# Masked cross-attention and rank-summed linear layer, each layer-normed with a residual

A Trainium2 kernel in Tile, and a series of changes to it. Each change is traced through the code, then its result is given.

The kernel walks 64 tiles of 128 rows: `attention` loads a tile into `xpool`, normalises and transposes it, forms masked scores against one batch's memory, and adds the softmax readout in place. `add_factors` streams the eight factor matrices through `fpool` in 16 steps and sums them into the resident tile `w`. `feed_forward` trails `attention` by `AHEAD` tiles, normalises the held tile again, multiplies it by `w` in PSUM, adds bias and residual, and stores it through the GpSimd DMA queue. TensorE does the matmuls and transposes, VectorE and GpSimd the arithmetic, and ScalarE the exponentials and the copies of transposes out of PSUM. Tile derives all semaphores from the tile accesses and hands a slot on when every accessor of its earlier tile has finished.

## The reference

~~~python
import numpy as np
import jax
import jax.numpy as jnp
def _softmax(x, axis=-1):
    return jax.nn.softmax(x, axis=axis)
def _gelu(x):
    return jax.nn.gelu(x, approximate=True)
def _silu(x):
    return jax.nn.silu(x)
def _sigmoid(x):
    return jax.nn.sigmoid(x)
def _layernorm(x, axis=-1, eps=1e-05):
    m = jnp.mean(x, axis=axis, keepdims=True)
    v = jnp.var(x, axis=axis, keepdims=True)
    return (x - m) / jnp.sqrt(v + eps)
def _scatter_add(tgt, idx, src, axis=0):
    return tgt.at[idx].add(src)
def _segment_sum(src, seg, n):
    return jax.ops.segment_sum(src, seg, n)
kernel_name = 'mk_xattn_ffn_d1_seqx_r2_b63e39'
def setup_inputs(seed: int=0):
    np.random.seed(seed)
    _w = jnp.asarray
    def _rec_inputs():
        import jax
        import jax.numpy as jnp
        _rk = jax.random.key(seed)
        x = -0.000125 + 0.9999 * jax.random.normal(jax.random.fold_in(_rk, 1), (8, 1024, 1024), jnp.float32)
        _lenS = 1024 - jax.random.randint(jax.random.fold_in(_rk, 7), (8,), 0, max(1, 1024 // 4) + 1, jnp.int32)
        _lenS2 = 64 - jax.random.randint(jax.random.fold_in(_rk, 8), (8,), 0, max(1, 64 // 4) + 1, jnp.int32)
        _ctx_2048P = jax.random.normal(jax.random.fold_in(_rk, 11), (8, 16, 1024), jnp.float32)
        _ctx_2048c = jax.random.dirichlet(jax.random.fold_in(_rk, 511), 0.3 * jnp.ones((16,), jnp.float32), (8, 64))
        _ctx_2048t = jnp.einsum('bsk,bkd->bsd', _ctx_2048c, _ctx_2048P)
        _ctx_2048t = _ctx_2048t * jax.lax.rsqrt(jnp.mean(jnp.square(_ctx_2048t)) + 1e-12) * 0.953939
        ctx_2048 = -0.000514642 + 1.00011 * (_ctx_2048t + 0.3 * jax.random.normal(jax.random.fold_in(_rk, 611), (8, 64, 1024), jnp.float32))
        _validS = jnp.arange(1024)[None, :] < _lenS[:, None]
        _validS2 = jnp.arange(64)[None, :] < _lenS2[:, None]
        _causal = jnp.tril(jnp.ones((1024, 1024), dtype=bool))
        mask_BxS2_bk0 = jnp.logical_not(jnp.broadcast_to(_validS2[:, :], (8, 64)))
        return (x, ctx_2048, mask_BxS2_bk0)
    x, ctx_2048, mask_BxS2_bk0 = _rec_inputs()
    def _L0_xattn_setup():
        import jax, jax.numpy as jnp
        import numpy as np
        key = jax.random.key(seed)
        k1, k2, k3 = jax.random.split(key, 3)
        B, S, D, M = (8, 1024, 1024, 128)
        hidden_states = jax.random.normal(k1, (B, S, D), dtype=jnp.float32)
        memory_tokens = jax.random.normal(k2, (B, M, D), dtype=jnp.float32)
        memory_mask = jax.random.randint(k3, (B, M), 0, 2).astype(jnp.bool_)
        return {'hidden_states': hidden_states, 'memory_tokens': memory_tokens, 'memory_mask': memory_mask}
    _L0_xattn_all = _L0_xattn_setup()
    _L0_xattn_in = {k: v for k, v in _L0_xattn_all.items() if k in ()}
    del _L0_xattn_all
    def _L0_ffn_setup():
        import math
        import jax, jax.numpy as jnp
        import numpy as np
        DIM = 1024
        RANK = 8
        B, T = (4, 2048)
        def _orthogonal(key, n):
            a = jax.random.normal(key, (n, n), dtype=jnp.float32)
            q, r = jnp.linalg.qr(a)
            q = q * jnp.sign(jnp.diagonal(r))[None, :]
            return q
        key = jax.random.key(seed)
        kx, kf = jax.random.split(key)
        x = jax.random.normal(kx, (B, T, DIM), dtype=jnp.float32)
        fkeys = jax.random.split(kf, RANK)
        factors = jnp.stack([_orthogonal(fkeys[r], DIM) * (r + 1) ** (-0.5) for r in range(RANK)])
        bias = jnp.zeros((DIM,), dtype=jnp.float32)
        return {'x': x, 'factors': factors, 'bias': bias}
    _L0_ffn_all = _L0_ffn_setup()
    _L0_ffn_in = {k: v for k, v in _L0_ffn_all.items() if k in ('factors', 'bias')}
    del _L0_ffn_all
    return {'x': x, 'ctx_2048': ctx_2048, 'mask_BxS2_bk0': mask_BxS2_bk0, 'L0_ffn_factors': _L0_ffn_in['factors'], 'L0_ffn_bias': _L0_ffn_in['bias']}
def reference(x, ctx_2048, mask_BxS2_bk0, L0_ffn_factors, L0_ffn_bias):
    import jax
    import jax.numpy as jnp
    def _L0_xattn_ref(hidden_states, memory_tokens, memory_mask):
        import jax, jax.numpy as jnp
        import numpy as np
        B, S, D = hidden_states.shape
        scale = 1.0 / jnp.sqrt(jnp.asarray(D, hidden_states.dtype))
        scores = jnp.einsum('bsd,bmd->bsm', hidden_states, memory_tokens) * scale
        neg_inf = jnp.asarray(-1e+30, scores.dtype)
        scores = jnp.where(memory_mask[:, None, :], scores, neg_inf)
        attn = jax.nn.softmax(scores, axis=-1)
        readout = jnp.einsum('bsm,bmd->bsd', attn, memory_tokens)
        valid_b = jnp.any(memory_mask, axis=-1)
        out = jnp.where(valid_b[:, None, None], readout, jnp.zeros_like(readout))
        return out
    def _L0_ffn_ref(x, factors, bias):
        import math
        import jax, jax.numpy as jnp
        import numpy as np
        DIM = 1024
        RANK = 8
        B, T = (4, 2048)
        def _orthogonal(key, n):
            a = jax.random.normal(key, (n, n), dtype=jnp.float32)
            q, r = jnp.linalg.qr(a)
            q = q * jnp.sign(jnp.diagonal(r))[None, :]
            return q
        rank = factors.shape[0]
        mixed = jnp.einsum('btd,rde->bte', x, factors)
        mixed = mixed / math.sqrt(rank) + bias
        return mixed
    x = x + _L0_xattn_ref(_layernorm(x, axis=-1), ctx_2048, mask_BxS2_bk0)
    x = x + _L0_ffn_ref(_layernorm(x, axis=-1), L0_ffn_factors, L0_ffn_bias)
    return x
_drawn_inputs = setup_inputs
def setup_inputs(seed=0):
    import zlib
    import numpy as np
    out = dict(_drawn_inputs(seed))
    spreads = {'L0_ffn_bias': (0.0, 0.1)}
    factors = {}
    for name, (base, spread) in spreads.items():
        noise = np.random.default_rng([zlib.crc32(name.encode()), seed]).standard_normal(out[name].shape)
        drawn = base * np.exp(spread * noise) if base else spread * noise
        out[name] = jnp.asarray(drawn.astype(out[name].dtype))
    for name, factor in factors.items():
        out[name] = (out[name] * factor).astype(out[name].dtype)
    return out
~~~

## The kernel

This version passes the check below.

~~~python
import math
from contextlib import ExitStack
import concourse.bass as bass
import concourse.tile as tile
from concourse import mybir
from concourse.bass import ts
from concourse.masks import make_identity
from concourse._compat import with_exitstack
F32 = mybir.dt.float32
AF = mybir.ActivationFunctionType
ALU = mybir.AluOpType
AX = mybir.AxisListType
EPS = 1e-5
NEG = 1e30
AHEAD = 14
@with_exitstack
def kernel_body(
    ctx: ExitStack,
    tc: tile.TileContext,
    x: bass.AP,
    mem: bass.AP,
    mask: bass.AP,
    factors: bass.AP,
    bias: bass.AP,
    out: bass.AP,
):
    nc = tc.nc
    P = 128
    B, S, D = x.shape
    M = mem.shape[1]
    R = factors.shape[0]
    NK = D // P
    NH = D // 512
    NT = B * S // P
    TPB = S // P
    RH = R // 2
    SCALE = 1.0 / math.sqrt(D)
    ISR = 1.0 / math.sqrt(R)
    xf = x.flatten_outer_dims()
    of = out.flatten_outer_dims()
    const = ctx.enter_context(tc.tile_pool(name="const", bufs=1))
    xpool = ctx.enter_context(tc.tile_pool(name="xpool", bufs=AHEAD + 6))
    fpool = ctx.enter_context(tc.tile_pool(name="fpool", bufs=3))
    work = ctx.enter_context(tc.tile_pool(name="work", bufs=2))
    small = ctx.enter_context(tc.tile_pool(name="small", bufs=4))
    ps_t = ctx.enter_context(tc.tile_pool(name="ps_t", bufs=2, space=bass.MemoryType.PSUM))
    ps_s = ctx.enter_context(tc.tile_pool(name="ps_s", bufs=2, space=bass.MemoryType.PSUM))
    ps_m = ctx.enter_context(tc.tile_pool(name="ps_m", bufs=4, space=bass.MemoryType.PSUM))
    ident = const.tile([P, P], F32, name="ident")
    make_identity(nc, ident)
    neghalf = const.tile([P, 1], F32, name="neghalf")
    nc.gpsimd.memset(neghalf, -0.5)
    mask_raw = const.tile([P, B, M], mask.dtype, name="mask_raw")
    nc.scalar.dma_start(
        mask_raw.rearrange("p b m -> p (b m)"),
        mask.rearrange("b m -> (b m)").partition_broadcast(P),
    )
    maskf = const.tile([P, B, M], F32, name="maskf")
    nc.vector.tensor_copy(maskf, mask_raw)
    valid = const.tile([P, B], F32, name="valid")
    nc.vector.tensor_reduce(valid, maskf, AX.X, ALU.max)
    nc.vector.tensor_scalar(maskf, maskf, NEG, -NEG, ALU.mult, ALU.add)
    bias_bc = const.tile([P, D], F32, name="bias_bc")
    nc.scalar.dma_start(bias_bc, bias.partition_broadcast(P))
    w = const.tile([P, NK, D], F32, name="w")
    fview = factors.rearrange("r (k p) e -> k p r e", p=P)
    def add_factors(step: int):
        k, half = divmod(step, 2)
        f = fpool.tile([P, RH, D], F32, tag="f", name=f"f_{step}")
        nc.sync.dma_start(f, fview[k, :, half * RH : (half + 1) * RH, :])
        if half == 0:
            nc.vector.tensor_add(w[:, k, :], f[:, 0, :], f[:, 1, :])
            for r in range(2, RH):
                nc.vector.tensor_add(w[:, k, :], w[:, k, :], f[:, r, :])
        else:
            for r in range(1, RH):
                nc.gpsimd.tensor_add(f[:, 0, :], f[:, 0, :], f[:, r, :])
            nc.vector.tensor_add(w[:, k, :], w[:, k, :], f[:, 0, :])
    def load_memory(b: int):
        m = work.tile([M, D], F32, tag="mem", name=f"mem_{b}")
        nc.scalar.dma_start(m, mem[b])
        pt = ps_t.tile([P, NK, M], F32, tag="tp", name=f"pmem_{b}")
        for k in range(NK):
            nc.tensor.transpose(pt[:, k, :], m[:, ts(k, P)], ident[:M, :M])
        mT = work.tile([P, NK, M], F32, tag="memT", name=f"memT_{b}")
        nc.scalar.copy(mT, pt)
        return m, mT
    def normed_transposed(src, name: str):
        stats = small.tile([P, NH, 6], F32, tag="stats", name=f"st_{name}")
        for n in range(NH):
            nc.vector.bn_stats(stats[:, n, :], src[:, ts(n, 512)])
        mv = small.tile([P, 2], F32, tag="mv", name=f"mv_{name}")
        nc.vector.bn_aggr(mv, stats)
        rstd = small.tile([P, 1], F32, tag="rstd", name=f"rs_{name}")
        nc.gpsimd.tensor_scalar_add(rstd, mv[:, 1:2], EPS)
        nc.gpsimd.tensor_tensor(rstd, rstd, neghalf, ALU.pow)
        h = work.tile([P, D], F32, tag="h", name=f"h_{name}")
        nc.vector.tensor_scalar(h, src, mv[:, 0:1], rstd, ALU.subtract, ALU.mult)
        hT = work.tile([P, NK, P], F32, tag="hT", name=f"hT_{name}", bufs=3)
        for g in range(NK // 4):
            pt = ps_t.tile([P, 4, P], F32, tag="tp", name=f"pt_{name}_{g}")
            for j in range(4):
                nc.tensor.transpose(pt[:, j, :], h[:, ts(4 * g + j, P)], ident)
            nc.scalar.copy(hT[:, 4 * g : 4 * g + 4, :], pt)
        return hT
    def attention(i: int, m, mT):
        b = i // TPB
        xt = xpool.tile([P, D], F32, tag="x", name=f"x_{i}")
        nc.sync.dma_start(xt, xf[ts(i, P), :])
        hT = normed_transposed(xt, f"a{i}")
        sc = ps_s.tile([P, M], F32, tag="s", name=f"sc_{i}")
        for k in range(NK):
            nc.tensor.matmul(sc, hT[:, k, :], mT[:, k, :], start=(k == 0), stop=(k == NK - 1))
        s = small.tile([P, M], F32, tag="sm", name=f"sm_{i}")
        nc.vector.scalar_tensor_tensor(s, sc, SCALE, maskf[:, b, :], ALU.mult, ALU.add)
        nmax = small.tile([P, 1], F32, tag="nmax", name=f"nmax_{i}")
        nc.vector.tensor_reduce(nmax, s, AX.X, ALU.max, negate=True)
        e = small.tile([P, M], F32, tag="e", name=f"e_{i}")
        den = small.tile([P, 1], F32, tag="den", name=f"den_{i}")
        nc.scalar.activation(e, s, AF.Exp, bias=nmax, accum_out=den)
        rden = small.tile([P, 1], F32, tag="rden", name=f"rden_{i}")
        nc.vector.reciprocal(rden, den)
        nc.vector.tensor_mul(rden, rden, valid[:, b : b + 1])
        pe = ps_s.tile([M, P], F32, tag="s", name=f"pe_{i}")
        nc.tensor.transpose(pe, e, ident)
        eT = small.tile([M, P], F32, tag="eT", name=f"eT_{i}")
        nc.scalar.copy(eT, pe)
        for n in range(NH):
            ro = ps_m.tile([P, 512], F32, tag="mm", name=f"ro_{i}_{n}")
            nc.tensor.matmul(ro, eT, m[:, ts(n, 512)], start=True, stop=True)
            nc.vector.scalar_tensor_tensor(
                xt[:, ts(n, 512)], ro, rden, xt[:, ts(n, 512)], ALU.mult, ALU.add
            )
        return xt
    def feed_forward(i: int, xt):
        hT = normed_transposed(xt, f"f{i}")
        nc.gpsimd.tensor_add(xt, xt, bias_bc)
        acc = [ps_m.tile([P, 512], F32, tag="mm", name=f"y_{i}_{n}") for n in range(NH)]
        for k in range(NK):
            for n in range(NH):
                nc.tensor.matmul(
                    acc[n], hT[:, k, :], w[:, k, ts(n, 512)], start=(k == 0), stop=(k == NK - 1)
                )
        for n in range(NH):
            nc.vector.scalar_tensor_tensor(
                xt[:, ts(n, 512)], acc[n], ISR, xt[:, ts(n, 512)], ALU.mult, ALU.add
            )
        nc.gpsimd.dma_start(of[ts(i, P), :], xt)
    NSTEP = 2 * NK
    done = 0
    held = {}
    m = mT = None
    for i in range(NT + AHEAD):
        if i < NT:
            if i % TPB == 0:
                m, mT = load_memory(i // TPB)
            held[i] = attention(i, m, mT)
        upto = NSTEP if i + 1 >= AHEAD else min(NSTEP, i + 1)
        while done < upto:
            add_factors(done)
            done += 1
        if i >= AHEAD:
            feed_forward(i - AHEAD, held.pop(i - AHEAD))
_INS = ["x", "ctx_2048", "mask_BxS2_bk0", "L0_ffn_factors", "L0_ffn_bias"]
_OUTS = [((8, 1024, 1024), "float32")]
def kernel(**inputs):
    import numpy as _np
    import concourse.bacc as _bacc
    import concourse.tile as _tile
    from concourse import mybir as _mybir
    from concourse.bass_utils import run_bass_kernel_spmd as _run
    nc = _bacc.Bacc("TRN2", target_bir_lowering=False, num_devices=1)
    arrays, args = {}, []
    for name in _INS:
        a = _np.ascontiguousarray(inputs[name])
        arrays[f"in_{name}_dram"] = a
        args.append(nc.dram_tensor(f"in_{name}_dram", a.shape, _mybir.dt.from_np(a.dtype), kind="ExternalInput").ap())
    for i, (shape, dtype) in enumerate(_OUTS):
        dt = _mybir.dt.from_np(_np.dtype(dtype))
        args.append(nc.dram_tensor(f"out_{i}_dram", shape, dt, kind="ExternalOutput").ap())
    with _tile.TileContext(nc) as tc:
        kernel_body(tc, *args)
    r = _run(nc, [arrays], core_ids=[0])
    got = tuple(r.results[0][f"out_{i}_dram"] for i in range(len(_OUTS)))
    return got[0]
~~~

## The check

Each version is built for the chip and then run in the instruction-level simulator with its race detector on. The run must end, and the outputs must be finite and agree with the reference within bounds. A version can fail by a data race (a PSUM bank conflict among them), a semaphore race, a deadlock, NaN or inf, wrong values, a read of memory that it has not written, or a refusal by the build. The simulator fills memory that was never written with NaN and refuses most reads of bytes that still belong to an earlier tile. Tile gives a tile its slot at its first write; tiles of one tag take their slots in the order in which the code first writes them, while other ready work may be reordered; a deadlock over slots is found when the kernel is built.

## Change 1, to the kernel above

~~~diff
--- before.py
+++ after.py
@@ -12,7 +12,7 @@
 AX = mybir.AxisListType
 EPS = 1e-5
 NEG = 1e30
-AHEAD = 14
+AHEAD = 10
 @with_exitstack
 def kernel_body(
     ctx: ExitStack,
~~~

The change lowers `AHEAD` from 14 to 10, which shortens the lag of `feed_forward` behind `attention` and shrinks `xpool` from 20 slots to 16. Two things are to be checked: whether all `NSTEP` calls of `add_factors` are traced before the first `feed_forward` reads `w`, and whether the slots of `xpool` cover every `xt` that `held` keeps live.

`NSTEP` is 16. While `i + 1` is below 10, `upto` is `i + 1`, so iterations 0 to 8 trace nine steps, one each. At `i` = 9 the test `i + 1 >= AHEAD` sets `upto` to 16, and the `while` loop traces the other seven. `if i >= AHEAD` first holds at `i` = 10. Every slice `w[:, k, :]` has received both halves in code before a matmul of `feed_forward` names it, and Tile makes that matmul wait for the adds.

Once `attention(i, m, mT)` is traced, `held` keeps tiles `i` − 10 to `i`, eleven tiles, against `AHEAD + 6` = 16 slots. Tile `i` takes the slot of tile `i` − 16. The last reader of that tile is `nc.gpsimd.dma_start(of[ts(i, P), :], xt)`, traced in iteration `i` − 6. The new load waits only on work six iterations earlier in the code, and that work reads nothing of the new tile, so no circle can form. The loop ends at `i` = 73, where tile 63 is popped and `held` is empty.

Verdict: it passes the check.

Result: the version passed the check.

## Change 2, to the kernel above

~~~diff
--- before.py
+++ after.py
@@ -39,8 +39,8 @@
     xf = x.flatten_outer_dims()
     of = out.flatten_outer_dims()
     const = ctx.enter_context(tc.tile_pool(name="const", bufs=1))
-    xpool = ctx.enter_context(tc.tile_pool(name="xpool", bufs=AHEAD + 6))
-    fpool = ctx.enter_context(tc.tile_pool(name="fpool", bufs=3))
+    xpool = ctx.enter_context(tc.tile_pool(name="xpool", bufs=AHEAD + 4))
+    fpool = ctx.enter_context(tc.tile_pool(name="fpool", bufs=2))
     work = ctx.enter_context(tc.tile_pool(name="work", bufs=2))
     small = ctx.enter_context(tc.tile_pool(name="small", bufs=4))
     ps_t = ctx.enter_context(tc.tile_pool(name="ps_t", bufs=2, space=bass.MemoryType.PSUM))
~~~

The change cuts `xpool` from `AHEAD + 6` slots to `AHEAD + 4` and `fpool` from three slots to two. Two things are to be checked: whether each `x` tile can get a slot while `held` keeps the earlier ones for `feed_forward`, and whether each `f` tile is released after its last add, so that the step two later can load into its slot.

With `AHEAD` = 14, `xpool` has 18 slots. After `attention` in iteration `i`, `held` keeps tiles `i` − 14 to `i`, which is 15 tiles. Tile `i` takes the slot of tile `i` − 18, whose last reader is `nc.gpsimd.dma_start(of[ts(i, P), :], xt)` in iteration `i` − 4. That store depends only on earlier code, so the load of tile `i` waits for it without a circle, and Tile holds the load until the store has completed.

`fpool` now holds two tiles of 4 × 1024 fp32, 16 KiB each. Step `s` takes the slot of step `s` − 2, which has the same `half`. For `half` 0 the accessors of `f` are its load and three VectorE adds into `w[:, k, :]`. For `half` 1 they are the load, three GpSimd adds into `f[:, 0, :]` and one VectorE add from it. All of them stand inside one call of `add_factors`, and nothing keeps `f` afterwards. Step `s` − 2 is therefore fully traced before the load of step `s`, and its release needs nothing from step `s` or later.

Verdict: it passes the check.

Result: the version passed the check.

## Change 3, on top of change 2

~~~diff
--- before.py
+++ after.py
@@ -12,7 +12,7 @@
 AX = mybir.AxisListType
 EPS = 1e-5
 NEG = 1e30
-AHEAD = 14
+AHEAD = 10
 @with_exitstack
 def kernel_body(
     ctx: ExitStack,
@@ -39,7 +39,7 @@
     xf = x.flatten_outer_dims()
     of = out.flatten_outer_dims()
     const = ctx.enter_context(tc.tile_pool(name="const", bufs=1))
-    xpool = ctx.enter_context(tc.tile_pool(name="xpool", bufs=AHEAD + 4))
+    xpool = ctx.enter_context(tc.tile_pool(name="xpool", bufs=AHEAD + 5))
     fpool = ctx.enter_context(tc.tile_pool(name="fpool", bufs=2))
     work = ctx.enter_context(tc.tile_pool(name="work", bufs=2))
     small = ctx.enter_context(tc.tile_pool(name="small", bufs=4))
@@ -96,7 +96,7 @@
         nc.gpsimd.tensor_tensor(rstd, rstd, neghalf, ALU.pow)
         h = work.tile([P, D], F32, tag="h", name=f"h_{name}")
         nc.vector.tensor_scalar(h, src, mv[:, 0:1], rstd, ALU.subtract, ALU.mult)
-        hT = work.tile([P, NK, P], F32, tag="hT", name=f"hT_{name}", bufs=3)
+        hT = work.tile([P, NK, P], F32, tag="hT", name=f"hT_{name}", bufs=4)
         for g in range(NK // 4):
             pt = ps_t.tile([P, 4, P], F32, tag="tp", name=f"pt_{name}_{g}")
             for j in range(4):
@@ -132,20 +132,64 @@
                 xt[:, ts(n, 512)], ro, rden, xt[:, ts(n, 512)], ALU.mult, ALU.add
             )
         return xt
-    def feed_forward(i: int, xt):
-        hT = normed_transposed(xt, f"f{i}")
-        nc.gpsimd.tensor_add(xt, xt, bias_bc)
-        acc = [ps_m.tile([P, 512], F32, tag="mm", name=f"y_{i}_{n}") for n in range(NH)]
-        for k in range(NK):
-            for n in range(NH):
+    KH = NK // 2
+    bq = [[w[:, kh * KH : (kh + 1) * KH, ts(nh, 512)] for nh in range(2)] for kh in range(2)]
+    t1 = const.tile([P, KH, 512], F32, name="t1")
+    t3 = const.tile([P, KH, 512], F32, name="t3")
+    t4 = const.tile([P, KH, 512], F32, name="t4")
+    def combine_factors():
+        nc.vector.tensor_sub(t1, bq[0][1], bq[0][0])
+        nc.vector.tensor_sub(t3, bq[1][1], bq[0][1])
+        nc.vector.tensor_sub(bq[0][1], bq[1][1], t1)
+        nc.vector.tensor_sub(t4, bq[1][0], bq[0][1])
+    def feed_forward(i: int, xa, xb):
+        ha = normed_transposed(xa, f"f{i}")
+        hb = normed_transposed(xb, f"f{i + 1}")
+        nc.gpsimd.tensor_add(xa, xa, bias_bc)
+        nc.gpsimd.tensor_add(xb, xb, bias_bc)
+        a11, a12 = ha[:, :KH, :], ha[:, KH:, :]
+        a21, a22 = hb[:, :KH, :], hb[:, KH:, :]
+        s1 = work.tile([P, KH, P], F32, tag="s1", name=f"s1_{i}")
+        nc.vector.tensor_add(s1, a21, a22)
+        s2 = work.tile([P, KH, P], F32, tag="s2", name=f"s2_{i}")
+        nc.vector.tensor_sub(s2, s1, a11)
+        s4 = work.tile([P, KH, P], F32, tag="s4", name=f"s4_{i}", bufs=1)
+        nc.vector.tensor_sub(s4, a12, s2)
+        nc.vector.tensor_sub(a21, a11, a21)
+        s3 = a21
+        banks = {}
+        def product(bank: str, lhs, rhs, first: bool):
+            if first:
+                banks[bank] = ps_m.tile([P, 512], F32, tag="mm", name=f"y{bank}_{i}")
+            for k in range(KH):
                 nc.tensor.matmul(
-                    acc[n], hT[:, k, :], w[:, k, ts(n, 512)], start=(k == 0), stop=(k == NK - 1)
+                    banks[bank],
+                    lhs[:, k, :],
+                    rhs[:, k, :],
+                    start=(first and k == 0),
+                    stop=(k == KH - 1),
+                    skip_group_check=True,
                 )
-        for n in range(NH):
+        def give(bank: str, xt, n: int):
             nc.vector.scalar_tensor_tensor(
-                xt[:, ts(n, 512)], acc[n], ISR, xt[:, ts(n, 512)], ALU.mult, ALU.add
+                xt[:, ts(n, 512)], banks[bank], ISR, xt[:, ts(n, 512)], ALU.mult, ALU.add
             )
-        nc.gpsimd.dma_start(of[ts(i, P), :], xt)
+        product("u", a11, bq[0][0], True)
+        give("u", xa, 0)
+        product("v", s1, t1, True)
+        give("v", xb, 1)
+        product("u", s2, bq[0][1], False)
+        give("u", xa, 1)
+        product("v", s4, bq[1][1], False)
+        give("v", xa, 1)
+        product("u", s3, t3, False)
+        give("u", xb, 1)
+        product("z", a12, bq[1][0], True)
+        give("z", xa, 0)
+        product("u", a22, t4, False)
+        give("u", xb, 0)
+        nc.gpsimd.dma_start(of[ts(i, P), :], xa)
+        nc.gpsimd.dma_start(of[ts(i + 1, P), :], xb)
     NSTEP = 2 * NK
     done = 0
     held = {}
@@ -159,8 +203,11 @@
         while done < upto:
             add_factors(done)
             done += 1
-        if i >= AHEAD:
-            feed_forward(i - AHEAD, held.pop(i - AHEAD))
+            if done == NSTEP:
+                combine_factors()
+        j = i - AHEAD
+        if j >= 0 and j % 2 == 1:
+            feed_forward(j - 1, held.pop(j - 1), held.pop(j))
 _INS = ["x", "ctx_2048", "mask_BxS2_bk0", "L0_ffn_factors", "L0_ffn_bias"]
 _OUTS = [((8, 1024, 1024), "float32")]
 def kernel(**inputs):
~~~

The change rewrites `feed_forward` to handle two tiles through seven half-size products over combined quadrants of `w`, and resizes `AHEAD`, `xpool` and `hT`. Two things are to be checked: whether the sums given from banks `u`, `v` and `z` add up to the four output quadrants, and whether `combine_factors` and the write to `a21` overwrite operands only after their last use in original form.

Let B11 to B22 be the quadrants in `bq` and T2 the rewritten `bq[0][1]`. Then `t1` = B12 − B11, `t3` = B22 − B12, T2 = B22 − `t1` and `t4` = B21 − T2. `xa` half 0 gets `a11`·B11 + `a12`·B21. `xa` half 1 gets `a11`·B11 + `s2`·T2 + `s1`·`t1` + `s4`·B22, which reduces to `a11`·B12 + `a12`·B22. In `xb` the sums reduce to A21·B11 + A22·B21 and A21·B12 + A22·B22. Each bank is a full 2 KiB tile, so `start` on `v` or `z` clears no bits of `u`. The Trainium skill, page "PSUM — Partial Sum Buffer", permits a synchronised read inside a group, and Tile orders each `give` between products.

`bq[0][1]` is rewritten after `t1` and `t3` have read B12, and no product uses B12. `combine_factors` runs once, at `i` = 9; the first pair comes at `i` = 11. The write to `a21` follows the add for `s1`, the only other reader of its original. Tile `i` reuses the `xpool` slot of tile `i` − 15, stored by iteration `i` − 4. The pools total 205.9375 KiB.

Verdict: it passes the check.

Result: the version passed the check.

## Change 4, on top of change 3

~~~diff
--- before.py
+++ after.py
@@ -12,7 +12,7 @@
 AX = mybir.AxisListType
 EPS = 1e-5
 NEG = 1e30
-AHEAD = 10
+AHEAD = 12
 @with_exitstack
 def kernel_body(
     ctx: ExitStack,
@@ -39,7 +39,7 @@
     xf = x.flatten_outer_dims()
     of = out.flatten_outer_dims()
     const = ctx.enter_context(tc.tile_pool(name="const", bufs=1))
-    xpool = ctx.enter_context(tc.tile_pool(name="xpool", bufs=AHEAD + 5))
+    xpool = ctx.enter_context(tc.tile_pool(name="xpool", bufs=AHEAD + 4))
     fpool = ctx.enter_context(tc.tile_pool(name="fpool", bufs=2))
     work = ctx.enter_context(tc.tile_pool(name="work", bufs=2))
     small = ctx.enter_context(tc.tile_pool(name="small", bufs=4))
@@ -153,7 +153,7 @@
         nc.vector.tensor_add(s1, a21, a22)
         s2 = work.tile([P, KH, P], F32, tag="s2", name=f"s2_{i}")
         nc.vector.tensor_sub(s2, s1, a11)
-        s4 = work.tile([P, KH, P], F32, tag="s4", name=f"s4_{i}", bufs=1)
+        s4 = work.tile([P, KH, P], F32, tag="s4", name=f"s4_{i}")
         nc.vector.tensor_sub(s4, a12, s2)
         nc.vector.tensor_sub(a21, a11, a21)
         s3 = a21
~~~

The change raises `AHEAD` from 10 to 12, sets `xpool` to `AHEAD + 4` slots, one more than before, and gives `s4` the two slots of its pool. Two things are to be checked: whether the pools together fit in the usable SBUF of a partition, and whether the slots of `xpool` cover the tiles in `held` until each pair reaches `feed_forward`.

Per partition, `const` holds `w` (32 KiB), `t1`, `t3` and `t4` (8 KiB each), `bias_bc` (4 KiB), `maskf` (2 KiB), `ident` and `mask_raw` (0.5 KiB each) and two tiles padded to 32 bytes: 63.0625 KiB. `xpool` holds 16 × 4 = 64 KiB and `fpool` 2 × 16 = 32 KiB. In `work`, `mem` takes 8 KiB, `memT` 4, `h` 8, `hT` 16, and `s1`, `s2` and `s4` 4 each: 48 KiB. These four pools sum to 207.0625 KiB. The Trainium skill, page "SBUF — State Buffer", gives about 208 KiB usable, so less than 1 KiB is left. The nine tags of `small` need 1248 bytes a set, and four sets need 4992 bytes. `small` is the last SBUF pool entered, and it does not fit.

The slots of `xpool` are sufficient in number. `held` peaks at 14 tiles, `i` − 13 to `i`. Tile `i` takes the slot of tile `i` − 16, whose pair is stored in iteration `i` − 4 or `i` − 3. Capacity alone decides: the build has no room for `small`.

Verdict: the build refuses it.

Result: the version was refused by the build.

~~~text
ValueError: Not enough space for pool "small" with 4.875 kb per partition, max_allocated=0 in MemoryType.SB. There was 0.78125 kb per partition left
  Pool allocated at kernel.py:45
  line 229, in kernel: kernel_body(tc, *args)
~~~

## Change 5, on top of change 3

~~~diff
--- before.py
+++ after.py
@@ -39,7 +39,7 @@
     xf = x.flatten_outer_dims()
     of = out.flatten_outer_dims()
     const = ctx.enter_context(tc.tile_pool(name="const", bufs=1))
-    xpool = ctx.enter_context(tc.tile_pool(name="xpool", bufs=AHEAD + 5))
+    xpool = ctx.enter_context(tc.tile_pool(name="xpool", bufs=AHEAD + 4))
     fpool = ctx.enter_context(tc.tile_pool(name="fpool", bufs=2))
     work = ctx.enter_context(tc.tile_pool(name="work", bufs=2))
     small = ctx.enter_context(tc.tile_pool(name="small", bufs=4))
@@ -153,7 +153,7 @@
         nc.vector.tensor_add(s1, a21, a22)
         s2 = work.tile([P, KH, P], F32, tag="s2", name=f"s2_{i}")
         nc.vector.tensor_sub(s2, s1, a11)
-        s4 = work.tile([P, KH, P], F32, tag="s4", name=f"s4_{i}", bufs=1)
+        s4 = work.tile([P, KH, P], F32, tag="s4", name=f"s4_{i}")
         nc.vector.tensor_sub(s4, a12, s2)
         nc.vector.tensor_sub(a21, a11, a21)
         s3 = a21
~~~

The change cuts `xpool` from `AHEAD + 5` slots to `AHEAD + 4` and lets `s4` use the two slots of `work` in place of one. Two things are to be checked: whether the pools fit in SBUF with the second `s4` slot, and whether the slots of `xpool` cover the tiles that `held` keeps until the paired `feed_forward` stores them.

`const` holds 63.0625 KiB per partition: `w` 32, `t1`, `t3` and `t4` 24 together, and 7.0625 for the bias, masks, identity and small tiles. `xpool` takes 14 × 4 = 56 KiB and `fpool` 2 × 16 = 32 KiB. `work` takes 8 for `mem`, 4 for `memT`, 8 for `h`, 16 for `hT`, and 4 each for `s1`, `s2` and `s4`, 48 KiB in all. `small` takes 4 × 1248 bytes, 4.875 KiB. The total is 203.9375 KiB, below the roughly 208 KiB that a partition offers after the DMA scratch.

A pair is consumed when `j % 2 == 1`. With `AHEAD` = 10, at an odd `j` the dictionary holds tiles `i` − 11 to `i` before the pops, 12 tiles against 14 slots. Tile `i` takes the slot of tile `i` − 14. If that index is odd, its pair is stored in iteration `i` − 4; if even, in iteration `i` − 3. Both stores stand before the load of tile `i` in code and need nothing from it, so each load gets its slot.

Verdict: it passes the check.

Result: the version passed the check.

## Change 6, on top of change 3

~~~diff
--- before.py
+++ after.py
@@ -96,7 +96,7 @@
         nc.gpsimd.tensor_tensor(rstd, rstd, neghalf, ALU.pow)
         h = work.tile([P, D], F32, tag="h", name=f"h_{name}")
         nc.vector.tensor_scalar(h, src, mv[:, 0:1], rstd, ALU.subtract, ALU.mult)
-        hT = work.tile([P, NK, P], F32, tag="hT", name=f"hT_{name}", bufs=4)
+        hT = work.tile([P, NK, P], F32, tag="hT", name=f"hT_{name}", bufs=3)
         for g in range(NK // 4):
             pt = ps_t.tile([P, 4, P], F32, tag="tp", name=f"pt_{name}_{g}")
             for j in range(4):
~~~

The change lowers the slots of the `hT` tag from four to three, while `feed_forward` still works on a pair of tiles. Two things are to be checked: whether `ha` and `hb` can both stay live through the last `product` without a cyclic wait for an `hT` slot, and whether the in-place write to `a21` comes after `s1` has read it.

The first writes of `hT` run in this order once pairs begin: attention 10, attention 11, `ha` and `hb` of pair 0, attention 12, attention 13, then the next pair. With three slots, `ha` takes the slot of attention 9 and `hb` that of attention 10; the `sc` matmuls that read those tiles are traced earlier. Attention 12 takes the slot of attention 11. Attention 13 takes the slot of `ha`, last read by `product("z", a12, bq[1][0], True)`. The next `ha` takes the slot of `hb`, last read by `product("u", a22, t4, False)`. Only two tiles live through a pair, no third is written inside it, and every wait points back in the code. No circle forms.

The original `a21` has one reader for `s1`, `nc.vector.tensor_add(s1, a21, a22)`. Subtractions for `s2` and `s4` follow, and then `nc.vector.tensor_sub(a21, a11, a21)`, whose output covers exactly its own input elements. Tile records the write after the read. `product("u", s3, t3, False)` reads the new values after it, and `a22` is a separate half.

Verdict: it passes the check.

Result: the version passed the check.
